# A change to a kernel

A Trainium2 kernel in Tile for eight cores. Each change is traced through the code before it is run; then its result is given, and at the end why.

## The inputs

From the reference program:

~~~python
kernel_name = 'mk_xattn_ffn_d1_seqx_r4_e6dd6f'
~~~

The reference program's inputs, by name, type and shape, before any split over the cores:

~~~text
x: bfloat16 [32, 128, 512]
ctx_2048: bfloat16 [32, 128, 512]
mask_Bx1xSxS_fk0: bfloat16 [32, 1, 128, 128]
L0_xattn_Wq: bfloat16 [512, 512]
L0_xattn_Wk: bfloat16 [512, 512]
L0_xattn_Wv: bfloat16 [512, 512]
L0_xattn_Wo: bfloat16 [512, 512]
L0_xattn_gate: bfloat16 [1, 32, 1, 1]
L0_ffn_router_w: bfloat16 [8, 512]
L0_ffn_w1: bfloat16 [8, 704, 512]
L0_ffn_w2: bfloat16 [8, 512, 352]
~~~

## The kernel

This version passes the check below. Parts that the changes do not touch are left out, as marked.

~~~python
import numpy as np
import ml_dtypes
from contextlib import ExitStack
from concourse import mybir
import concourse.bass as bass
from concourse.replica_groups import get_cc_xor_peer_info
BF = mybir.dt.bfloat16
F32 = mybir.dt.float32
F16 = mybir.dt.float16
ACT = mybir.ActivationFunctionType
ALU = mybir.AluOpType
AX = mybir.AxisListType
ENG = mybir.EngineType
NBLK = 11
NT = 2
T0 = 1
GROUP = [list(range(8))]
ALLC = ("core_a", "core_b", "hbm")
MT = [(0, 128), (128, 128), (256, 96)]
def input_shard_spec():
    return {
        "x": (ALLC, None, None),
        "ctx_2048": (ALLC, None, None),
        "mask_Bx1xSxS_fk0": (ALLC, None, None, None),
        "L0_ffn_w1": (ALLC, None, None),
        "L0_ffn_w2": (ALLC, None, None),
    }
def _consts():
# ... lines 29 to 34 left out
    ident = np.eye(128, dtype=np.float32)
# ... lines 36 to 44 left out
def kernel(tc, ins, outs):
    nc = tc.nc
    x, ctx, mask = ins["x"], ins["ctx_2048"], ins["mask_Bx1xSxS_fk0"]
# ... lines 48 to 53 left out
    with ExitStack() as es:
        P1 = es.enter_context(tc.sbuf_pool(name="const", bufs=1))
        W3 = es.enter_context(tc.sbuf_pool(name="work3", bufs=3))
        ea = ExitStack()
        PA = ea.enter_context(tc.sbuf_pool(name="attn", bufs=1))
        WK = ea.enter_context(tc.sbuf_pool(name="work", bufs=2))
        WT = ea.enter_context(tc.sbuf_pool(name="workt", bufs=3))
        ew = ExitStack()
        PSU = es.enter_context(tc.psum_pool(name="psu", bufs=6))
        PSO = es.enter_context(tc.psum_pool(name="pso", bufs=2))
        def sc():
            return PSU.tile([128, 512], F32, name="sc", tag="u")
        def pm():
            return PSU.tile([128, 512], F32, name="pm", tag="u")
        def pmb():
            return PSU.tile([128, 1024], BF, name="pmb", tag="u")
        xs = PA.tile([128, 4, 512], BF, name="xs")
        cs = PA.tile([128, 4, 512], BF, name="cs")
        wq = PA.tile([128, 4, 512], BF, name="wq")
        wk = PA.tile([128, 4, 512], BF, name="wk")
        wv = PA.tile([128, 4, 512], BF, name="wv")
        wo = PA.tile([128, 4, 512], BF, name="wo")
        ident = P1.tile([128, 128], BF, name="ident")
        gt = PA.tile([128, 32], BF, name="gt")
        rope = PA.tile([128, 4, 16], F32, name="rope")
        ms = PA.tile([128, 4, 128], BF, name="ms")
        PW = ew.enter_context(tc.sbuf_pool(name="wts", bufs=1))
        w1 = PW.tile([128, 6, 512], BF, name="w1")
        w2 = PW.tile([128, 4, 352], BF, name="w2")
        w1d, w2d = ins["L0_ffn_w1"], ins["L0_ffn_w2"]
        wr = lambda n: ins[n].rearrange("(k p) n -> p k n", p=128)
        cst = P1.tile([128, 321], BF, name="cst")
        tri, iota, tri8 = cst[:, 0:128], cst[:, 128:256], cst[:, 256:320]
        tokid = P1.tile([128, NT], F16, name="tokid")
        sel = P1.tile([8, 8, 128], BF, name="sel")
        ones = P1.tile([128, 128], BF, name="ones")
        rw = PW.tile([8, 512], BF, name="rw")
        gts = PA.tile([128, 32], F32, name="gts")
        nc.scalar.preload_act_table_set("exp_and_others")
        ld = nc.sync.dma_start
        ld(xs[:, 0, :], x[0, :, :])
        ld(ident[:], ident_d[:])
        ld(cs[:, 0, :], ctx[0, :, :])
        ld(wk[:], wr("L0_xattn_Wk"))
        ld(wq[:], wr("L0_xattn_Wq"))
        ld(rope[:].rearrange("p a b -> p (a b)"), rope_d[:])
        ld(wv[:], wr("L0_xattn_Wv"))
        ld(xs[:, 1, :], x[1, :, :])
        for g in range(2):
            for m, (o, n) in enumerate(MT):
                ld(w1[:n, g * 3 + m, :], w1d[0, g * 352 + o : g * 352 + o + n, :])
        ld(cs[:, 1, :], ctx[1, :, :])
# ... lines 106 to 115 left out
        NB = 3
        QA, KA, AKA, VA, AVA = [], [], [], [], []
        nhalf = P1.tile([128, 4], F32, name="nhalf")
        nc.gpsimd.memset(nhalf[:], -0.5)
        nc.gpsimd.memset(ones[:], 1.0)
        for i in range(NB):
            if i < 2:
                eng = (nc.vector, nc.gpsimd)[i]
                q = PA.tile([128, 32, 32], BF, name=f"qa{i}")
                k = PA.tile([128, 32, 32], BF, name=f"ka{i}")
                ak = PA.tile([128, 32, 32], BF, name=f"aka{i}")
# ... lines 127 to 131 left out
            v = PA.tile([128, 32, 17], BF, name=f"va{i}")
            nc.gpsimd.memset(v[:, :, 16:17], 1.0)
            av = PA.tile([128, 32, 17], BF, name=f"ava{i}")
            nc.gpsimd.memset(av[:, :, 16:17], 1.0)
            VA.append(v); AVA.append(av)
        x2 = P1.tile([128, 4, 512], F32, name="x2")
        OH = P1.tile([128, 2, 4, 8], BF, name="OH")
        OM = P1.tile([128, 4, 8], BF, name="OM")
        CW = P1.tile([128, 4, 2], F32, name="CW")
        SL = P1.tile([128, 2, NT], mybir.dt.uint32, name="SL")
        h2T3 = P1.tile([128, 4, 128], BF, name="h2T3")
        cwT = P1.tile([8, 128], BF, name="cwT")
        h2d = nc.dram_tensor("h2d", [NT * 128, 512], BF)
        yd = nc.dram_tensor("yd", [NBLK * 128, 512], BF)
        negM = PA.tile([128, 4], F32, name="negM")
        mk = PA.tile([128, 4], BF, name="mk")
        rcs = PA.tile([128, 4, 4, 2, 8], F32, name="rcs")
        def rstd(mv, n):
            v = WK.tile([128, n], F32, name=f"rv{n}")
            y = WK.tile([128, n], F32, name=f"ry{n}")
            nc.gpsimd.tensor_scalar(v[:], mv[:, :, 1], 1e-5, None, ALU.add)
            nc.gpsimd.tensor_tensor(y[:], v[:], nhalf[:, 0:n], ALU.pow)
            return y
        def stats(mv, i, src):
            st = WK.tile([128, 6], F32, name="st")
            nc.vector.bn_stats(st[:], src)
            nc.vector.bn_aggr(mv[:, i, :], st[:])
        def norm(dst, src, mv, rs, i):
            nc.vector.tensor_scalar(dst, src, mv[:, i, 0:1], rs[:, i : i + 1], ALU.subtract, ALU.mult)
        def transpose4(dst, src, eng):
            pt = pmb()
            for k in range(4):
                nc.tensor.transpose(pt[:, k * 128 : k * 128 + 128], src[:, k * 128 : k * 128 + 128], ident[:])
            v = pt[:, :512].rearrange("p (k t) -> p k t", k=4)
            if eng == "act":
                nc.scalar.copy(dst, v)
            else:
                nc.vector.tensor_copy(dst, v)
        def proj(xT, w):
            p = pm()
            for k in range(4):
                nc.tensor.matmul(p[:], xT[:, k, :], w[:, k, :], start=(k == 0), stop=(k == 3))
            return p
        def transposeG(dst, src, g0, g1, eng):
            pt = pmb()
            for g in range(g0, g1):
                nc.tensor.transpose(pt[:, (g - g0) * 128 : (g - g0) * 128 + 128], src[:, g * 4 : g * 4 + 4, :].rearrange("p a b -> p (a b)"), ident[:])
            v = pt[:, : (g1 - g0) * 128].rearrange("p (g t) -> p g t", t=128)
            if eng == "act":
                nc.scalar.copy(dst, v)
            else:
                nc.vector.tensor_copy(dst, v)
        def rope_mul(p, c, s):
            qs = WK.tile([128, 32, 16], BF, name="qs")
            nc.scalar.copy(qs[:].rearrange("p h d -> p (h d)"), p[:])
            t1 = WK.tile([128, 32, 16], BF, name="t1")
            t2 = WK.tile([128, 32, 16], BF, name="t2")
            for hf in range(2):
                nc.gpsimd.tensor_tensor(
                    t2[:, :, hf * 8 : hf * 8 + 8], qs[:, :, (1 - hf) * 8 : (1 - hf) * 8 + 8],
                    rope[:, s : s + 1, hf * 8 : hf * 8 + 8].broadcast_to([128, 32, 8]), ALU.mult)
            nc.gpsimd.tensor_tensor(t1[:], qs[:], rope[:, c : c + 1, :].broadcast_to([128, 32, 16]), ALU.mult)
            return t1, t2
        def masks():
            pt = pmb()
            for b in range(4):
                nc.tensor.transpose(pt[:, b * 128 : b * 128 + 128], ms[:, b, :], ident[:])
            nc.vector.tensor_reduce(mk[:], pt[:, :512].rearrange("p (b q) -> p b q", b=4), AX.X, ALU.max)
            nc.vector.tensor_reduce(negM[:], ms[:], AX.X, ALU.max)
            nc.vector.tensor_scalar(negM[:], negM[:], -1.0, None, ALU.mult)
        state = {}
        hs = PA.tile([128, 4, 512], BF, name="hs")
        def ln1(b):
            yield [f"x{b}"], "D.7 G.7", []
            mv = WK.tile([128, 1, 2], F32, name="mv1")
            stats(mv, 0, xs[:, b, :])
            rs = rstd(mv, 1)
            yield [], "D.32", [f"hs{b}"]
            norm(hs[:, b, :], xs[:, b, :], mv, rs, 0)
        def front(b):
            i = b % NB
            fe, FE = ("act", "A.5") if b < 2 else ("dve", "D.35")
            f8, F8 = ("act", "A.95") if b < 2 else ("dve", "D.6")
            yield [f"c{b}", f"fa{b - 2}", f"fb{b - 3}", f"bk{b - 3}"], "P.27 " + FE, []
            Q, K, AK = QA[b % 2], KA[b % 2], AKA[b % 2]
            hT = WK.tile([128, 4, 128], BF, name="hT")
            cT = WK.tile([128, 4, 128], BF, name="cT")
            KT = WT.tile([128, 2, 8, 128], BF, name="KT")
            QT = WK.tile([128, 8, 128], BF, name="QT")
            QT2 = WT.tile([128, 8, 128], BF, name="QT2")
            state[b] = (KT, QT, QT2)
            transpose4(cT[:], cs[:, b, :], fe)
            yield ["wk"], "P1.05 A.48", []
            p = proj(cT, wk)
            nc.scalar.copy(AK[:, :, 0:16], p[:].rearrange("p (h d) -> p h d", d=16))
            yield [f"hs{b}"], "P.27 A.48", []
            transpose4(hT[:], hs[:, b, :], "act")
            yield ["wq", "rope"], "P1.05 A.48 G2.4", [f"tq{b}"]
            p = proj(hT, wq)
            tq = rope_mul(p, 0, 1)
            yield [], "P.53 " + F8, [f"kt1{b}"]
            transposeG(KT[:, 1, :, :], AK, 0, 8, f8)
            yield [], "P1.05 A.48 G2.4", [f"tk{b}"]
            p = proj(hT, wk)
            tk = rope_mul(p, 2, 3)
            yield ["wv"], "P1.05 A.48", []
            p = proj(hT, wv)
            nc.scalar.copy(VA[i][:, :, 0:16], p[:].rearrange("p (h d) -> p h d", d=16))
            yield [f"tq{b}", f"fb{b - 2}"], "D.34 P.53 D.6", [f"qt{b}"]
            nc.vector.tensor_tensor(Q[:, :, 0:16], tq[0][:], tq[1][:], ALU.add)
            transposeG(QT[:], Q, 0, 8, "dve")
            yield ["wv"], "P1.05 A.48", []
            p = proj(cT, wv)
            nc.scalar.copy(AVA[i][:, :, 0:16], p[:].rearrange("p (h d) -> p h d", d=16))
            yield [f"tk{b}", "mk"], "D.45 P.53 " + F8, [f"fa{b}"]
            nc.vector.tensor_tensor(K[:, :, 0:16], tk[0][:], tk[1][:], ALU.add)
            nc.vector.tensor_copy(K[:, :, 16:17], mk[:, b : b + 1].unsqueeze(2).broadcast_to([128, 32, 1]))
            transposeG(KT[:, 0, :, :], K, 0, 8, f8)
        def rowmax(b):
            yield [f"qt{b}", f"kt1{b}"], "P.35 D1.2", []
            Q = QA[b % 2]
            KT, QT, QT2 = state[b]
            m = WK.tile([128, 8, 4], F32, name="m")
            def smax(j2):
                ts = [sc(), sc()]
                for g in range(8):
                    for dj in range(2):
                        j = j2 + dj
                        nc.tensor.matmul(ts[dj][:, g * 64 : g * 64 + 64], QT[32 * j : 32 * j + 16, g, :],
                                         KT[32 * j : 32 * j + 16, 1, g, 0:64], start=True, stop=True, skip_group_check=True)
                for dj in range(2):
                    nc.vector.tensor_reduce(m[:, :, j2 + dj], ts[dj][:].rearrange("p (a k) -> p a k", a=8), AX.X, ALU.max)
            smax(0)
            yield [], "P.35 D1.6", [f"m0{b}"]
            smax(2)
            nc.vector.tensor_scalar(Q[:, :, 17], m[:].rearrange("p g j -> p (g j)"), -1.0, -60.0, ALU.mult, ALU.add)
            yield [f"m0{b}"], "P.53 D.6", [f"q0{b}", f"q1{b}", f"fb{b}"]
            transposeG(QT2[:], Q, 0, 8, "dve")
        atts = {}
        def back(b):
            yield [f"q0{b}", f"fa{b}", f"bk{b - 1}"], "", []
            i = b % NB
            KT, QT, QT2 = state[b]
            att = WK.tile([128, 512], BF, name="att")
            atts[b] = att
            def scores(u, s):
                ts = [sc(), sc()]
                qq = QT2
                g4, j2 = (u // 2) * 4, (u % 2) * 2
                for a in range(4):
                    for k in range(2):
                        j = j2 + k
                        g = g4 + a
                        c = a * 128
                        nc.tensor.matmul(ts[k][:, c : c + 128], KT[32 * j : 32 * j + 32, s, g, :],
                                         qq[32 * j : 32 * j + 32, g, :], start=True, stop=True, skip_group_check=True)
                ps = []
                for k in range(2):
                    pT = W3.tile([128, 4, 128], BF, name="pT", bufs=4)
                    nc.scalar.activation(pT[:].rearrange("p a k -> p (a k)"), ts[k][:], ACT.Exp,
                                         bias=(negM[:, b : b + 1] if s == 0 else 0.0))
                    ps.append(pT)
                return ps
            def av(O, u, s, ps):
                vv = (VA, AVA)[s][i]
                g4, j2 = (u // 2) * 4, (u % 2) * 2
                for k in range(2):
                    for a in range(4):
                        nc.tensor.matmul(O[:, s, a * 2 + k, :], ps[k][:, a, :], vv[:, (g4 + a) * 4 + j2 + k, :],
                                         start=True, stop=True, skip_group_check=True)
            def finish(O, u):
                g4, j2 = (u // 2) * 4, (u % 2) * 2
                rc = rcs[:, b, u, :, :]
                nc.vector.reciprocal(rc, O[:, :, :, 16])
                rv = rc[:, 1, :].rearrange("p (a k) -> p a k", k=2)
                nc.vector.tensor_tensor(rv, rv, gts[:].rearrange("p (g j) -> p g j", j=4)[:, g4 : g4 + 4, j2 : j2 + 2], ALU.mult)
                o1 = WK.tile([128, 2, 8, 16], F32, name="o1")
                nc.vector.tensor_tensor(o1[:], O[:, :, :, 0:16], rc.unsqueeze(3).broadcast_to([128, 2, 8, 16]), ALU.mult)
                ov_ = att[:].rearrange("p (g j d) -> p g j d", j=4, d=16)[:, g4 : g4 + 4, j2 : j2 + 2, :]
                of = o1[:].rearrange("p s (a k) d -> p s a k d", k=2)
                nc.gpsimd.tensor_tensor(ov_, of[:, 0], of[:, 1], ALU.add)
            units = [(u, s) for u in range(4) for s in range(2)]
            Os, ps = {}, {}
            for n in range(9):
                if n < 8:
                    u, s = units[n]
                    yield [f"q{u // 2}{b}", f"fa{b}", f"bk{b - 1}"], "P.27 A.97", [f"p{b}{n}"]
                    ps[n] = scores(u, s)
                if n > 0:
                    u, s = units[n - 1]
                    g = [f"o{b}"] if n == 8 else []
                    yield [f"p{b}{n - 1}"], "P.24" + (" D.17 D.15 D.4 G.42" if s else ""), g + ([f"bk{b}"] if n == 8 else [])
                    if s == 0:
                        Ot = PSO.tile([128, 512], F32, name="O")
                        Os[u] = Ot[:, :272].rearrange("p (s h d) -> p s h d", s=2, d=17)
                    av(Os[u], u, s, ps[n - 1])
                    if s == 1:
                        finish(Os[u], u)
        def tail(b):
            yield [f"o{b}"], "P.27 A.48", []
            aT = WK.tile([128, 4, 128], BF, name="aT")
            transpose4(aT[:], atts[b], "act")
            yield ["wo"], "P1.05 D.6 D.75 D.15 G.7", [f"r{b}"]
            p = proj(aT, wo)
            nc.vector.tensor_tensor(x2[:, b, :], p[:], xs[:, b, :], ALU.add)
            mv = WK.tile([128, 1, 2], F32, name="mv1")
            stats(mv, 0, x2[:, b, :])
            rs = rstd(mv, 1)
            yield [f"r{b}"], "D.46", [f"h{b}"]
            h2 = WK.tile([128, 512], BF, name="h2")
            norm(h2[:], x2[:, b, :], mv, rs, 0)
            yield [f"h{b}"], "P.27 A.48", []
            sp, ti = T0 <= b < T0 + NT, b - T0
            h2T = h2T3
            if sp:
                nc.sync.dma_start(h2d[ti * 128 : ti * 128 + 128, :], h2[:])
                h2T = WK.tile([128, 4, 128], BF, name="h2T")
            transpose4(h2T[:], h2, "act")
            yield ["rT"], "P.13 D.2 D.2 D.2 A.2", [f"e{b}"]
            p = pm()
            for k in range(4):
                nc.tensor.matmul(p[:, :8], h2T[:, k, :], rT[:, k, :], start=(k == 0), stop=(k == 3))
            lg = WK.tile([128, 8], F32, name="lg")
            nc.vector.tensor_copy(lg[:], p[:, :8])
            tp = WK.tile([128, 8], F32, name="tp")
            nc.vector.max(tp[:], lg[:])
            mi = WK.tile([128, 8], mybir.dt.uint32, name="mi")
            nc.vector.max_index(mi[:], tp[:], lg[:])
            mf = WK.tile([128, 2, 1], F32, name="mf")
            nc.vector.tensor_copy(mf[:, :, 0], mi[:, 0:2])
            dl = WK.tile([128, 1], F32, name="dl")
            nc.vector.tensor_tensor(dl[:], tp[:, 1:2], tp[:, 0:1], ALU.subtract)
            ex = WK.tile([128, 1], F32, name="ex")
            nc.scalar.activation(ex[:], dl[:], ACT.Exp)
            yield [f"e{b}"], "D.25 D.2 D.2 D.2", [f"tl{b}"] if sp else []
            nc.vector.tensor_tensor(OH[:, :, b, :], iota[:, 0:8].unsqueeze(1).broadcast_to([128, 2, 8]), mf[:].broadcast_to([128, 2, 8]), ALU.is_equal)
            if sp:
                nc.vector.tensor_tensor(OM[:, b, :], OH[:, 0, b, :], OH[:, 1, b, :], ALU.add)
            yield [f"e{b}"], "D.25 D.2", [] if sp else [f"tl{b}"]
            nc.vector.tensor_scalar(dl[:], ex[:], 1.0, None, ALU.add)
            nc.vector.reciprocal(CW[:, b, 0:1], dl[:])
            nc.vector.tensor_tensor(CW[:, b, 1:2], ex[:], CW[:, b, 0:1], ALU.mult)
            if not sp:
                cf = WK.tile([128, 8], F32, name="cf")
                cw = WK.tile([128, 8], BF, name="cw")
                nc.vector.tensor_scalar(cf[:], OH[:, 0, b, :], CW[:, b, 0:1], None, ALU.mult)
                nc.vector.scalar_tensor_tensor(cw[:], OH[:, 1, b, :], CW[:, b, 1:2], cf[:], ALU.mult, ALU.add)
                pt = pmb()
                nc.tensor.transpose(pt[:8, :128], cw[:], ident[:])
                nc.vector.tensor_copy(cwT[:], pt[:8, :128])
        tok = dict.fromkeys("x0 x1 x2 x3 c0 c1 c2 c3 wk wq wv wo rope w1 w2 ms gt rw ev".split(), 0)
        for b in range(-4, 0):
            for n in ("fa", "fb", "bk"):
                tok[f"{n}{b}"] = 0
        def run(*streams):
            todo = []
            for si, (g, n, t0, d) in enumerate(streams):
                todo += [(t0 + d * (k + 0.5) / n, si) for k in range(n)]
            todo = [si for _, si in sorted(todo)]
            head = [next(st[0]) for st in streams]
            while todo:
                for k, si in enumerate(todo):
                    if head[si] is None or all(n in tok for n in head[si][0]):
                        break
                todo.pop(k)
                if head[si] is not None:
                    for g in head[si][2]:
                        tok[g] = 0
                    head[si] = next(streams[si][0], None)
            assert all(h is None for h in head)
        mine = PW.tile([128, 4352], BF, name="mine")
        every = P1.tile([128, 8, 4352], BF, name="every")
        rT = PA.tile([128, 4, 8], BF, name="rT")
        def weights():
# ... lines 406 to 424 left out
            yield ["rw"], "P.1 D.1", ["rT"]
            with tc.collective(replica_groups=GROUP, shared_outs=[every[:]], sems=1) as cc:
                (recv,) = cc.sems
                cc.remote_dma_broadcast_einops(every[:], mine[:], remote_sem=recv, repeat="R p f -> S p R f")
                cc.wait_inc(recv, 16, acquire=[every[:]])
            pt = pmb()
            for k in range(4):
                nc.tensor.transpose(pt[:, k * 8 : k * 8 + 8], rw[:, k * 128 : k * 128 + 128], ident[:8, :8])
            nc.vector.tensor_copy(rT[:].rearrange("p k e -> p (k e)"), pt[:, :32])
        def misc():
            yield ["ms"], "P.27 D.6 D.6 D.1", ["mk"]
            masks()
            yield ["gt"], "A.12", []
            nc.scalar.activation(gts[:], gt[:], ACT.Tanh)
            for t in range(NT):
                nc.vector.tensor_scalar(tokid[:, t : t + 1], cst[:, 320:321], 128.0 * t, None, ALU.add)
        ov = xs
        I32, U32 = mybir.dt.int32, mybir.dt.uint32
        regs, idx = {}, {}
        def dispatch():
            yield [f"tl{T0 + t}" for t in range(NT)], "P.2", []
            p = pm()
            for t in range(NT):
                nc.tensor.matmul(p[:, t * 8 : t * 8 + 8], tri, OM[:, T0 + t, :], start=True, stop=(t == 0), skip_group_check=True)
                for u in range(t):
                    nc.tensor.matmul(p[:, t * 8 : t * 8 + 8], ones[:], OM[:, T0 + u, :], start=False, stop=(u == t - 1), skip_group_check=True)
            for t in range(NT):
                nc.tensor.matmul(p[:, NT * 8 : NT * 8 + 8], ones[:], OM[:, T0 + t, :], start=(t == 0), stop=(t == NT - 1), skip_group_check=True)
            rt = PM.tile([128, NT * 8 + 8], F32, name="rt", bufs=1)
            nc.vector.tensor_copy(rt[:], p[:, 0 : NT * 8 + 8])
            rk, tot = rt[:, 0 : NT * 8].rearrange("p (t e) -> p t e", t=NT), rt[:, NT * 8 : NT * 8 + 8]
            nb = PM.tile([128, 1, 8], F32, name="nb", bufs=1)
            nc.vector.tensor_scalar(nb[:, 0, :], tot, 0.5, None, ALU.is_gt)
            g = PM.tile([128, NT, 8], F32, name="g", bufs=1)
            nc.vector.tensor_scalar(g[:], rk, 127.5, None, ALU.is_gt)
            for k in range(1, NT):
                nc.vector.scalar_tensor_tensor(nb[:, 0, :], tot, 128.0 * k + 0.5, nb[:, 0, :], ALU.is_gt, ALU.add)
            bp = PM.tile([128, 2, NT, 8], F32, name="bp", bufs=1)
            for k in range(2, NT):
                nc.vector.scalar_tensor_tensor(g[:], rk, 128.0 * k - 0.5, g[:], ALU.is_gt, ALU.add)
            nc.vector.scalar_tensor_tensor(bp[:, 1, :, :], g[:], -128.0, rk, ALU.mult, ALU.add)
            st8 = PM.tile([128, 8, 8], F32, name="st8", bufs=1)
            nc.vector.tensor_tensor(st8[:], nb[:].broadcast_to([128, 8, 8]), tri8.rearrange("p (a b) -> p a b", a=8), ALU.mult)
            st = PM.tile([128, 1, 8], F32, name="st_", bufs=1)
            nc.vector.tensor_reduce(st[:, 0, :], st8[:], AX.X, ALU.add)
            nc.vector.tensor_tensor(bp[:, 0, :, :], g[:], st[:].broadcast_to([128, NT, 8]), ALU.add)
            pr = PM.tile([128, 2, 2, NT * 8], F32, name="pr", bufs=1)
            for c in range(2):
                nc.vector.tensor_tensor(pr[:, c], bp[:].rearrange("p b t e -> p b (t e)"),
                                        OH[:, c, T0 : T0 + NT, :].rearrange("p t e -> p (t e)").unsqueeze(1).broadcast_to([128, 2, NT * 8]), ALU.mult)
            V = PM.tile([128, 2, 2, NT, 1], F32, name="V", bufs=1)
            nc.vector.tensor_reduce(V[:].rearrange("p c b t o -> p (c b t o)"), pr[:].rearrange("p c b (t e) -> p (c b t) e", e=8), AX.X, ALU.add)
            A = PM.tile([128, 2, NT, 128], F16, name="A", bufs=1)
            B = PM.tile([128, 2, NT, NBLK], F16, name="B", bufs=1)
            for c in range(2):
                nc.vector.tensor_tensor(A[:, c], iota.unsqueeze(1).broadcast_to([128, NT, 128]), V[:, c, 1].broadcast_to([128, NT, 128]), ALU.is_equal)
                nc.vector.tensor_tensor(B[:, c], iota[:, 0:NBLK].unsqueeze(1).broadcast_to([128, NT, NBLK]), V[:, c, 0].broadcast_to([128, NT, NBLK]), ALU.is_equal)
                nc.vector.tensor_tensor(B[:, c], B[:, c], tokid[:].unsqueeze(2).broadcast_to([128, NT, NBLK]), ALU.mult)
            yield [], "P.3 D.2", ["ix"]
            p = pm()
            for c in range(2):
                for t in range(NT):
                    nc.tensor.matmul(p[:, 0:NBLK], A[:, c, t, :], B[:, c, t, :], start=(c + t == 0), stop=(c + t == NT))
            ix = PM.tile([128, NBLK], U32, name="ix", bufs=1)
            nc.vector.tensor_copy(ix[:], p[:, 0:NBLK])
            idx[0] = ix
            en = PM.tile([1, 1, 8], F32, name="en", bufs=1)
            nc.vector.tensor_tensor(en[:, 0, :], st[0:1, 0, :], nb[0:1, 0, :], ALU.add)
            le = PM.tile([1, NBLK, 8], F32, name="le", bufs=1)
            nc.vector.tensor_tensor(le[:], en[:].broadcast_to([1, NBLK, 8]), iota[0:1, 0:NBLK].unsqueeze(2).broadcast_to([1, NBLK, 8]), ALU.is_le)
            eb = PM.tile([1, NBLK], F32, name="eb", bufs=1)
            nc.vector.tensor_reduce(eb[:], le[:], AX.X, ALU.add)
            ei = PM.tile([1, NBLK], I32, name="ei", bufs=1)
            nc.vector.tensor_scalar(ei[:], eb[:], 7.0, None, ALU.min)
            _, rv = nc.values_load_multi_w_load_instructions(
                ei[0:1, :], engines=(ENG.PE,), min_val=0, max_val=7, skip_runtime_bounds_check_because="clamped to 0..7 above")
            regs[0] = rv
            nc.vector.scalar_tensor_tensor(SL[:], V[:, :, 0, :, 0], 128.0, V[:, :, 1, :, 0], ALU.mult, ALU.add)
        def blocks():
            X, XT, G = {}, {}, {}
            def gather(i):
                if i < NBLK:
                    X[i] = PM.tile([128, 512], BF, name="xr", bufs=4)
                    nc.gpsimd.indirect_dma_start(out=X[i][:], out_offset=None, in_=h2d[:, :],
                                                 in_offset=bass.IndirectOffsetOnAxis(ap=idx[0][:, i : i + 1], axis=0))
            def tx(i):
                if i < NBLK:
                    XT[i] = PM.tile([128, 4, 128], BF, name="xT")
                    transpose4(XT[i][:], X[i], "dve")
            yield ["ix"], "", []
            for i in range(4):
                gather(i)
            tx(0)
            for i in range(NBLK + 2):
                yield [], "", ["y"] if i == NBLK + 1 else []
                gather(i + 4)
                tx(i + 1)
                j = i - 2
                if j >= 0:
                    pt = pmb()
                    for m, (o, n) in enumerate(MT):
                        nc.tensor.transpose(pt[:n, m * 128 : m * 128 + 128], G[j][:, o : o + n], ident[:])
                    gT = PM.tile([128, 3, 128], BF, name="gT")
                    nc.vector.tensor_copy(gT[:, 0:2, :], pt[:, 0:256].rearrange("p (m t) -> p m t", m=2))
                    nc.vector.tensor_copy(gT[:96, 2, :], pt[:96, 256:384])
                if i < NBLK:
                    wb = every[:, bass.ds(regs[0][i], 1), :]
                    pg, pu = sc(), sc()
                    for q, p in enumerate((pg, pu)):
                        for k in range(4):
                            o = k * 704 + q * 352
                            nc.tensor.matmul(p[:, :352], XT[i][:, k, :], wb[:, 0, o : o + 352], start=(k == 0), stop=(k == 3))
                    th = PM.tile([128, 352], BF, name="th")
                    nc.scalar.activation(th[:], pg[:, :352], ACT.Tanh, scale=0.5)
                    tg = PM.tile([128, 352], BF, name="tg")
                    nc.vector.scalar_tensor_tensor(tg[:], th[:], 1.0, pg[:, :352], ALU.add, ALU.mult)
                    G[i] = PM.tile([128, 352], BF, name="ga", bufs=3)
                    nc.vector.scalar_tensor_tensor(G[i][:], tg[:], 0.5, pu[:, :352], ALU.mult, ALU.mult)
                if j >= 0:
                    wb = every[:, bass.ds(regs[0][j], 1), :]
                    p = pm()
                    for m, (o, n) in enumerate(MT):
                        nc.tensor.matmul(p[:], gT[:n, m, :], wb[:n, 0, 2816 + m * 512 : 2816 + m * 512 + 512], start=(m == 0), stop=(m == 2))
                    y = PM.tile([128, 512], BF, name="y")
                    nc.scalar.copy(y[:], p[:])
                    nc.sync.dma_start(yd[j * 128 : j * 128 + 128, :], y[:])
        def combine(cc, ov, full):
            yield ["y"], "", []
            ys = {}
            for t in range(NT):
                for c in range(2):
                    ys[t, c] = yc = PM.tile([128, 512], BF, name=f"yc{c}")
                    nc.gpsimd.indirect_dma_start(out=yc[:], out_offset=None, in_=yd[:, :],
                                                 in_offset=bass.IndirectOffsetOnAxis(ap=SL[:, c, t : t + 1], axis=0))
            for t in range(NT):
                b = T0 + t
                yield [], "G2.0 D.6 D.6", [f"mo{b}"]
                for c in range(2):
                    o = x2[:, b, :] if c == 0 else ov[:, b, :]
                    nc.vector.scalar_tensor_tensor(o, ys[t, c][:], CW[:, b, c : c + 1], x2[:, b, :], ALU.mult, ALU.add)
                send_chunk(tc, cc, b, full, ov, outv)
        def dense(t, cc, ov, full):
            for e in range(8):
                yield ["ev", f"tl{t}"], "", []
                if e == 0:
                    acts = PM.tile([128, 24, 128], BF, name="acts", bufs=1)
                ew1 = every[:, e, 0:2816].rearrange("p (k c) -> p k c", k=4)
                p = pm()
                nc.tensor.matmul(p[:, :128], sel[:, e, :], cwT[:], start=True, stop=True)
                cb = W3.tile([128, 128], BF, name="cb")
                nc.scalar.copy(cb[:], p[:, :128])
                for m, (o, n) in enumerate(MT):
                    yield [], "", []
                    pg = pm()
                    for q in range(2):
                        for k in range(4):
                            nc.tensor.matmul(pg[:n, q * 128 : q * 128 + 128], ew1[:, k, q * 352 + o : q * 352 + o + n], h2T3[:, k, :],
                                             start=(k == 0), stop=(k == 3), skip_group_check=True)
                    th = W3.tile([128, 128], BF, name="thd")
                    nc.scalar.activation(th[:n, :], pg[:n, 0:128], ACT.Tanh, scale=0.5)
                    tg = W3.tile([128, 128], BF, name="tgd")
                    nc.vector.scalar_tensor_tensor(tg[:n, :], th[:n, :], 1.0, pg[:n, 0:128], ALU.add, ALU.mult)
                    tu = W3.tile([128, 128], BF, name="tud")
                    nc.vector.tensor_tensor(tu[:n, :], tg[:n, :], pg[:n, 128:256], ALU.mult)
                    nc.gpsimd.tensor_tensor(acts[:n, e * 3 + m, :], tu[:n, :], cb[:n, :], ALU.mult)
            yield [], "", []
            p = PSO.tile([128, 512], F32, name="O")
            for e in range(8):
                ew2 = every[:, e, 2816:4352].rearrange("p (m c) -> p m c", m=3)
                for m, (o, n) in enumerate(MT):
                    nc.tensor.matmul(p[:], acts[:n, e * 3 + m, :], ew2[:n, m, :],
                                     start=(e == 0 and m == 0), stop=(e == 7 and m == 2))
            nc.vector.tensor_tensor(ov[:, t, :], p[:], x2[:, t, :], ALU.add)
            send_chunk(tc, cc, t, full, ov, outv)
        run((ln1(0), 2, 0, 0.01), (front(0), 10, 0.02, 0.7), (ln1(1), 2, 0.1, 0.3), (misc(), 2, 0.35, 0.1), (weights(), 8, 0.3, 0.7), (rowmax(0), 3, 0.7, 0.6),
            (front(1), 10, 0.5, 0.8))
        ew.close()
        PM = ea.enter_context(tc.sbuf_pool(name="moe", bufs=2))
        full = nc.dram_tensor("full_d", [4, 8, 128, 512], BF)[:, :, :, :]
        outv = out.rearrange("(r t) p n -> t r p n", r=8)
        with tc.collective(replica_groups=GROUP, shared_outs=[full], sems=4) as cc:
            run((back(0), 18, 1.4, 1), (rowmax(1), 3, 1.4, 0.8), (ln1(2), 2, 1.2, 0.3), (front(2), 10, 1.5, 0.8), (back(1), 18, 2.4, 1), (rowmax(2), 3, 2.4, 0.8),
                (ln1(3), 2, 1.9, 0.3), (front(3), 10, 2.4, 0.9), (tail(0), 7, 2.45, 0.6), (back(2), 18, 3.4, 1), (rowmax(3), 3, 3.3, 0.8), (tail(1), 7, 3.45, 0.5),
                (dense(0, cc, ov, full), 33, 3.3, 1.7), (back(3), 18, 4.3, 1), (tail(2), 7, 4.4, 0.6), (dispatch(), 2, 5.0, 0.1))
            with tc.manual_schedule(engines={ENG.PE, ENG.Activation, ENG.DVE, ENG.Pool}):
                run((tail(3), 7, 0, 0.5), (blocks(), NBLK + 3, 0.03, 1), (combine(cc, ov, full), 3, 1.02, 0.6), (dense(3, cc, ov, full), 33, 1.04, 1))
        ea.close()
def send_chunk(tc, cc, t, full, ov, outv):
    nc = tc.nc
    for arm in tc.SwitchCoreId([ENG.Pool, ENG.SP], n=128):
        r = arm.logical % 8
        if r != 0:
            pi = get_cc_xor_peer_info(arm.logical, r, node_id_4=arm.node_id_4)
            cc.remote_dma(full[t, r, :, :], ov[:, t, :], remote_sem=cc.sems[t], pid=pi.peer_pid,
                          routing_id=pi.peer_routing_id, dma_engine_mask=pi.peer_dma_mask)
        else:
            if t == 0:
                cc.wait_entry_barrier(synchronizes=[full])
            total = 0
            for p in range(1, 8):
                pi = get_cc_xor_peer_info(arm.logical + p, p, node_id_4=arm.node_id_4)
                total += bin(pi.peer_dma_mask).count("1")
            cc.wait_inc(cc.sems[t], total, acquire=[full])
            nc.sync.dma_start(outv[t, 0, :, :], ov[:, t, :])
            nc.sync.dma_start(outv[t, 1:8, :, :], full[t, 1:8, :, :])
~~~

## The check

Each version is built for the chip and then run in the instruction-level simulator with its race detector on. The run must end, and the outputs must be finite and agree with the reference within bounds. A version can fail by a data race, a semaphore race, a deadlock, NaN or inf, wrong values, a read of memory that it has not written, or a refusal by the build. The simulator fills memory that was never written with NaN and refuses most reads of bytes that still belong to an earlier tile. Tile gives a tile its slot at its first write; tiles of one tag take their slots in the order in which the code first writes them, while other ready work may be reordered; a deadlock over slots is found when the kernel is built.

## Change 1, to the kernel above

~~~diff
--- before.py
+++ after.py
@@ -12,6 +12,7 @@
 AX = mybir.AxisListType
 ENG = mybir.EngineType
 NBLK = 11
+SUM_HI, SUM_LO = 1e30, 1e-33
 NT = 2
 T0 = 1
 GROUP = [list(range(8))]
@@ -88,7 +89,7 @@
         sel = P1.tile([8, 8, 128], BF, name="sel")
         ones = P1.tile([128, 128], BF, name="ones")
         rw = PW.tile([8, 512], BF, name="rw")
-        gts = PA.tile([128, 32], F32, name="gts")
+        gts = PA.tile([128, 4, 2, 8], F32, name="gts")
         nc.scalar.preload_act_table_set("exp_and_others")
         ld = nc.sync.dma_start
         ld(xs[:, 0, :], x[0, :, :])
@@ -146,6 +147,8 @@
         negM = PA.tile([128, 4], F32, name="negM")
         mk = PA.tile([128, 4], BF, name="mk")
         rcs = PA.tile([128, 4, 4, 2, 8], F32, name="rcs")
+        fl = PA.tile([128, 4, 2], F32, name="fl")
+        bad = PA.tile([128, 1], F32, name="bad")
         def rstd(mv, n):
             v = WK.tile([128, n], F32, name=f"rv{n}")
             y = WK.tile([128, n], F32, name=f"ry{n}")
@@ -199,6 +202,10 @@
             nc.vector.tensor_reduce(mk[:], pt[:, :512].rearrange("p (b q) -> p b q", b=4), AX.X, ALU.max)
             nc.vector.tensor_reduce(negM[:], ms[:], AX.X, ALU.max)
             nc.vector.tensor_scalar(negM[:], negM[:], -1.0, None, ALU.mult)
+            mn = WK.tile([128, 4], F32, name="mn")
+            nc.vector.tensor_reduce(mn[:], pt[:, :512].rearrange("p (b q) -> p b q", b=4), AX.X, ALU.min)
+            nc.vector.tensor_tensor(mn[:], mk[:], mn[:], ALU.is_gt)
+            nc.vector.tensor_reduce(bad[:], mn[:], AX.X, ALU.add)
         state = {}
         hs = PA.tile([128, 4, 512], BF, name="hs")
         def ln1(b):
@@ -267,13 +274,12 @@
             nc.vector.tensor_scalar(Q[:, :, 17], m[:].rearrange("p g j -> p (g j)"), -1.0, -60.0, ALU.mult, ALU.add)
             yield [f"m0{b}"], "P.53 D.6", [f"q0{b}", f"q1{b}", f"fb{b}"]
             transposeG(QT2[:], Q, 0, 8, "dve")
-        atts = {}
+        att4 = PA.tile([128, 4, 512], BF, name="att4")
         def back(b):
             yield [f"q0{b}", f"fa{b}", f"bk{b - 1}"], "", []
             i = b % NB
             KT, QT, QT2 = state[b]
-            att = WK.tile([128, 512], BF, name="att")
-            atts[b] = att
+            att = att4[:, b]
             def scores(u, s):
                 ts = [sc(), sc()]
                 qq = QT2
@@ -303,11 +309,11 @@
                 g4, j2 = (u // 2) * 4, (u % 2) * 2
                 rc = rcs[:, b, u, :, :]
                 nc.vector.reciprocal(rc, O[:, :, :, 16])
-                rv = rc[:, 1, :].rearrange("p (a k) -> p a k", k=2)
-                nc.vector.tensor_tensor(rv, rv, gts[:].rearrange("p (g j) -> p g j", j=4)[:, g4 : g4 + 4, j2 : j2 + 2], ALU.mult)
+                rg = WK.tile([128, 2, 8], F32, name="rg")
+                nc.vector.tensor_tensor(rg[:], rc, gts[:, u], ALU.mult)
                 o1 = WK.tile([128, 2, 8, 16], F32, name="o1")
-                nc.vector.tensor_tensor(o1[:], O[:, :, :, 0:16], rc.unsqueeze(3).broadcast_to([128, 2, 8, 16]), ALU.mult)
-                ov_ = att[:].rearrange("p (g j d) -> p g j d", j=4, d=16)[:, g4 : g4 + 4, j2 : j2 + 2, :]
+                nc.vector.tensor_tensor(o1[:], O[:, :, :, 0:16], rg[:].unsqueeze(3).broadcast_to([128, 2, 8, 16]), ALU.mult)
+                ov_ = att.rearrange("p (g j d) -> p g j d", j=4, d=16)[:, g4 : g4 + 4, j2 : j2 + 2, :]
                 of = o1[:].rearrange("p s (a k) d -> p s a k d", k=2)
                 nc.gpsimd.tensor_tensor(ov_, of[:, 0], of[:, 1], ALU.add)
             units = [(u, s) for u in range(4) for s in range(2)]
@@ -327,10 +333,15 @@
                     av(Os[u], u, s, ps[n - 1])
                     if s == 1:
                         finish(Os[u], u)
+            r2 = rcs[:, b].rearrange("p u s h -> p (u s h)")
+            nc.vector.tensor_reduce(fl[:, b, 0:1], r2, AX.X, ALU.max)
+            nc.vector.tensor_reduce(fl[:, b, 1:2], r2, AX.X, ALU.min)
+            nc.vector.scalar_tensor_tensor(bad[:], fl[:, b, 0:1], SUM_HI, bad[:], ALU.is_gt, ALU.add)
+            nc.vector.scalar_tensor_tensor(bad[:], fl[:, b, 1:2], SUM_LO, bad[:], ALU.is_lt, ALU.add)
         def tail(b):
             yield [f"o{b}"], "P.27 A.48", []
             aT = WK.tile([128, 4, 128], BF, name="aT")
-            transpose4(aT[:], atts[b], "act")
+            transpose4(aT[:], att4[:, b], "act")
             yield ["wo"], "P1.05 D.6 D.75 D.15 G.7", [f"r{b}"]
             p = proj(aT, wo)
             nc.vector.tensor_tensor(x2[:, b, :], p[:], xs[:, b, :], ALU.add)
@@ -435,12 +446,18 @@
             yield ["ms"], "P.27 D.6 D.6 D.1", ["mk"]
             masks()
             yield ["gt"], "A.12", []
-            nc.scalar.activation(gts[:], gt[:], ACT.Tanh)
+            nc.gpsimd.memset(gts[:], 1.0)
+            for u in range(4):
+                g4, j2 = (u // 2) * 4, (u % 2) * 2
+                nc.scalar.activation(gts[:, u, 1, :].rearrange("p (a k) -> p a k", k=2),
+                                     gt[:].rearrange("p (g j) -> p g j", j=4)[:, g4 : g4 + 4, j2 : j2 + 2], ACT.Tanh)
             for t in range(NT):
                 nc.vector.tensor_scalar(tokid[:, t : t + 1], cst[:, 320:321], 128.0 * t, None, ALU.add)
         ov = xs
         I32, U32 = mybir.dt.int32, mybir.dt.uint32
         regs, idx = {}, {}
+        onef = P1.tile([128, 1], F32, name="onef")
+        nc.gpsimd.memset(onef[:], 1.0)
         def dispatch():
             yield [f"tl{T0 + t}" for t in range(NT)], "P.2", []
             p = pm()
@@ -485,20 +502,14 @@
             for c in range(2):
                 for t in range(NT):
                     nc.tensor.matmul(p[:, 0:NBLK], A[:, c, t, :], B[:, c, t, :], start=(c + t == 0), stop=(c + t == NT))
-            ix = PM.tile([128, NBLK], U32, name="ix", bufs=1)
-            nc.vector.tensor_copy(ix[:], p[:, 0:NBLK])
-            idx[0] = ix
+            nc.vector.tensor_copy(idx[0][:], p[:, 0:NBLK])
             en = PM.tile([1, 1, 8], F32, name="en", bufs=1)
             nc.vector.tensor_tensor(en[:, 0, :], st[0:1, 0, :], nb[0:1, 0, :], ALU.add)
             le = PM.tile([1, NBLK, 8], F32, name="le", bufs=1)
             nc.vector.tensor_tensor(le[:], en[:].broadcast_to([1, NBLK, 8]), iota[0:1, 0:NBLK].unsqueeze(2).broadcast_to([1, NBLK, 8]), ALU.is_le)
             eb = PM.tile([1, NBLK], F32, name="eb", bufs=1)
             nc.vector.tensor_reduce(eb[:], le[:], AX.X, ALU.add)
-            ei = PM.tile([1, NBLK], I32, name="ei", bufs=1)
             nc.vector.tensor_scalar(ei[:], eb[:], 7.0, None, ALU.min)
-            _, rv = nc.values_load_multi_w_load_instructions(
-                ei[0:1, :], engines=(ENG.PE,), min_val=0, max_val=7, skip_runtime_bounds_check_because="clamped to 0..7 above")
-            regs[0] = rv
             nc.vector.scalar_tensor_tensor(SL[:], V[:, :, 0, :, 0], 128.0, V[:, :, 1, :, 0], ALU.mult, ALU.add)
         def blocks():
             X, XT, G = {}, {}, {}
@@ -548,7 +559,7 @@
                     y = PM.tile([128, 512], BF, name="y")
                     nc.scalar.copy(y[:], p[:])
                     nc.sync.dma_start(yd[j * 128 : j * 128 + 128, :], y[:])
-        def combine(cc, ov, full):
+        def combine():
             yield ["y"], "", []
             ys = {}
             for t in range(NT):
@@ -562,19 +573,17 @@
                 for c in range(2):
                     o = x2[:, b, :] if c == 0 else ov[:, b, :]
                     nc.vector.scalar_tensor_tensor(o, ys[t, c][:], CW[:, b, c : c + 1], x2[:, b, :], ALU.mult, ALU.add)
-                send_chunk(tc, cc, b, full, ov, outv)
-        def dense(t, cc, ov, full):
+                send_chunk(tc, cc, b, b, 0, 512, full, ov, outv)
+        def dense1(t):
             for e in range(8):
                 yield ["ev", f"tl{t}"], "", []
-                if e == 0:
-                    acts = PM.tile([128, 24, 128], BF, name="acts", bufs=1)
                 ew1 = every[:, e, 0:2816].rearrange("p (k c) -> p k c", k=4)
                 p = pm()
                 nc.tensor.matmul(p[:, :128], sel[:, e, :], cwT[:], start=True, stop=True)
                 cb = W3.tile([128, 128], BF, name="cb")
                 nc.scalar.copy(cb[:], p[:, :128])
                 for m, (o, n) in enumerate(MT):
-                    yield [], "", []
+                    yield [], "", [f"ac{t}"] if (e, m) == (7, 2) else []
                     pg = pm()
                     for q in range(2):
                         for k in range(4):
@@ -587,43 +596,135 @@
                     tu = W3.tile([128, 128], BF, name="tud")
                     nc.vector.tensor_tensor(tu[:n, :], tg[:n, :], pg[:n, 128:256], ALU.mult)
                     nc.gpsimd.tensor_tensor(acts[:n, e * 3 + m, :], tu[:n, :], cb[:n, :], ALU.mult)
-            yield [], "", []
-            p = PSO.tile([128, 512], F32, name="O")
-            for e in range(8):
-                ew2 = every[:, e, 2816:4352].rearrange("p (m c) -> p m c", m=3)
-                for m, (o, n) in enumerate(MT):
-                    nc.tensor.matmul(p[:], acts[:n, e * 3 + m, :], ew2[:n, m, :],
-                                     start=(e == 0 and m == 0), stop=(e == 7 and m == 2))
-            nc.vector.tensor_tensor(ov[:, t, :], p[:], x2[:, t, :], ALU.add)
-            send_chunk(tc, cc, t, full, ov, outv)
+        def dense2(t, ch, splits):
+            w = 512 // splits
+            for i in range(splits):
+                yield [f"ac{t}"], "", []
+                p = PSO.tile([128, 512], F32, name="O")
+                for e in range(8):
+                    ew2 = every[:, e, 2816:4352].rearrange("p (m c) -> p m c", m=3)
+                    for m, (o, n) in enumerate(MT):
+                        nc.tensor.matmul(p[:, :w], acts[:n, e * 3 + m, :], ew2[:n, m, i * w : i * w + w],
+                                         start=(e == 0 and m == 0), stop=(e == 7 and m == 2))
+                nc.vector.tensor_tensor(ov[:, t, i * w : i * w + w], p[:, :w], x2[:, t, i * w : i * w + w], ALU.add)
+                send_chunk(tc, cc, ch + i, t, i * w, w, full, ov, outv)
+        def exact(b):
+            Q, K, AK, V, AV = QA[0], KA[0], AKA[0], VA[0], AVA[0]
+            hT = WK.tile([128, 4, 128], BF, name="hT")
+            cT = WK.tile([128, 4, 128], BF, name="cT")
+            KT = WT.tile([128, 2, 8, 128], BF, name="KT")
+            QT = WK.tile([128, 8, 128], BF, name="QT")
+            QT2 = WT.tile([128, 8, 128], BF, name="QT2")
+            transpose4(hT[:], hs[:, b, :], "act")
+            transpose4(cT[:], cs[:, b, :], "act")
+            for dst, c in ((Q, 0), (K, 2)):
+                t1, t2 = rope_mul(proj(hT, wq if c == 0 else wk), c, c + 1)
+                nc.vector.tensor_tensor(dst[:, :, 0:16], t1[:], t2[:], ALU.add)
+            for dst, xT, w in ((AK, cT, wk), (V, hT, wv), (AV, cT, wv)):
+                p = proj(xT, w)
+                nc.scalar.copy(dst[:, :, 0:16], p[:].rearrange("p (h d) -> p h d", d=16))
+            transposeG(KT[:, 0, :, :], K, 0, 8, "dve")
+            transposeG(KT[:, 1, :, :], AK, 0, 8, "dve")
+            transposeG(QT[:], Q, 0, 8, "dve")
+            m = WK.tile([128, 2, 32], F32, name="mx")
+            for s in range(2):
+                for g4 in range(0, 8, 4):
+                    for j in range(4):
+                        t = sc()
+                        tv = t[:].rearrange("p (a k) -> p a k", a=4)
+                        if s == 0:
+                            nc.tensor.matmul(tv, ident[:], ms[:, b : b + 1, :].broadcast_to([128, 4, 128]), start=True, stop=False, skip_group_check=True)
+                        for a in range(4):
+                            nc.tensor.matmul(t[:, a * 128 : a * 128 + 128], QT[32 * j : 32 * j + 16, g4 + a, :], KT[32 * j : 32 * j + 16, s, g4 + a, :],
+                                             start=(s == 1), stop=True, skip_group_check=True)
+                        nc.vector.tensor_reduce(m[:, s].rearrange("p (g j) -> p g j", j=4)[:, g4 : g4 + 4, j], tv, AX.X, ALU.max)
+            nc.vector.tensor_scalar(m[:], m[:], -1.0, None, ALU.mult)
+            pc = WK.tile([128, 2, 32], BF, name="pc")
+            for i in range(3):
+                nc.vector.tensor_copy(pc[:], m[:])
+                nc.vector.tensor_tensor(m[:], m[:], pc[:], ALU.subtract)
+                for s in range(2):
+                    nc.vector.tensor_copy(Q[:, :, 16 + 3 * s + i], pc[:, s, :])
+            transposeG(QT2[:], Q, 0, 8, "dve")
+            for u in range(4):
+                g4, j2 = (u // 2) * 4, (u % 2) * 2
+                Ot = PSO.tile([128, 512], F32, name="O")
+                O = Ot[:, :272].rearrange("p (s h d) -> p s h d", s=2, d=17)
+                for s in range(2):
+                    for k in range(2):
+                        j = j2 + k
+                        t = sc()
+                        if s == 0:
+                            nc.tensor.matmul(t[:].rearrange("p (a k) -> p a k", a=4), ms[:, b, :], ident[:].unsqueeze(1).broadcast_to([128, 4, 128]),
+                                             start=True, stop=False, skip_group_check=True)
+                        for a in range(4):
+                            nc.tensor.matmul(t[:, a * 128 : a * 128 + 128], KT[32 * j : 32 * j + 32, s, g4 + a, :], QT2[32 * j : 32 * j + 32, g4 + a, :],
+                                             start=(s == 1), stop=True, skip_group_check=True)
+                        pT = W3.tile([128, 4, 128], BF, name="pT", bufs=4)
+                        nc.scalar.activation(pT[:].rearrange("p a k -> p (a k)"), t[:], ACT.Exp)
+                        for a in range(4):
+                            nc.tensor.matmul(O[:, s, a * 2 + k, :], pT[:, a, :], (V, AV)[s][:, (g4 + a) * 4 + j, :], start=True, stop=True, skip_group_check=True)
+                rg = WK.tile([128, 2, 8], F32, name="rg")
+                nc.vector.reciprocal(rg[:], O[:, :, :, 16])
+                nc.vector.tensor_tensor(rg[:], rg[:], gts[:, u], ALU.mult)
+                o1 = WK.tile([128, 2, 8, 16], F32, name="o1")
+                nc.vector.tensor_tensor(o1[:], O[:, :, :, 0:16], rg[:].unsqueeze(3).broadcast_to([128, 2, 8, 16]), ALU.mult)
+                ov_ = att4[:, b].rearrange("p (g j d) -> p g j d", j=4, d=16)[:, g4 : g4 + 4, j2 : j2 + 2, :]
+                of = o1[:].rearrange("p s (a k) d -> p s a k d", k=2)
+                nc.gpsimd.tensor_tensor(ov_, of[:, 0], of[:, 1], ALU.add)
+        def fallback():
+            p = pm()
+            nc.tensor.matmul(p[0:1, 0:1], bad[:], onef[:], start=True, stop=True)
+            bi = PM.tile([1, 1], I32, name="bi", bufs=1)
+            nc.vector.tensor_copy(bi[:], p[0:1, 0:1])
+            flag = nc.values_load(bi[0:1, 0:1], engines=(ENG.PE, ENG.Activation, ENG.DVE, ENG.Pool, ENG.SP), min_val=0, max_val=65535,
+                                  skip_runtime_bounds_check_because="a count of at most 128 * 12 rows")
+            with tc.If(flag > 0):
+                for z in (QA[0], KA[0], AKA[0]):
+                    nc.vector.memset(z[:].rearrange("p a b -> p (a b)").bitcast(F32), 0.0)
+                nc.vector.memset(KA[0][:, :, 16:19], 1.0)
+                nc.vector.memset(AKA[0][:, :, 19:22], 1.0)
+                for b in range(4):
+                    exact(b)
+                for g in [tail(b) for b in range(3)] + [dense1(0), dispatch()]:
+                    for _ in g:
+                        pass
         run((ln1(0), 2, 0, 0.01), (front(0), 10, 0.02, 0.7), (ln1(1), 2, 0.1, 0.3), (misc(), 2, 0.35, 0.1), (weights(), 8, 0.3, 0.7), (rowmax(0), 3, 0.7, 0.6),
             (front(1), 10, 0.5, 0.8))
         ew.close()
         PM = ea.enter_context(tc.sbuf_pool(name="moe", bufs=2))
+        acts = PM.tile([128, 24, 128], BF, name="acts", bufs=1)
+        idx[0] = PM.tile([128, NBLK], U32, name="ix", bufs=1)
+        ei = PM.tile([1, NBLK], I32, name="ei", bufs=1)
         full = nc.dram_tensor("full_d", [4, 8, 128, 512], BF)[:, :, :, :]
         outv = out.rearrange("(r t) p n -> t r p n", r=8)
-        with tc.collective(replica_groups=GROUP, shared_outs=[full], sems=4) as cc:
+        with tc.collective(replica_groups=GROUP, shared_outs=[full], sems=5) as cc:
             run((back(0), 18, 1.4, 1), (rowmax(1), 3, 1.4, 0.8), (ln1(2), 2, 1.2, 0.3), (front(2), 10, 1.5, 0.8), (back(1), 18, 2.4, 1), (rowmax(2), 3, 2.4, 0.8),
                 (ln1(3), 2, 1.9, 0.3), (front(3), 10, 2.4, 0.9), (tail(0), 7, 2.45, 0.6), (back(2), 18, 3.4, 1), (rowmax(3), 3, 3.3, 0.8), (tail(1), 7, 3.45, 0.5),
-                (dense(0, cc, ov, full), 33, 3.3, 1.7), (back(3), 18, 4.3, 1), (tail(2), 7, 4.4, 0.6), (dispatch(), 2, 5.0, 0.1))
+                (dense1(0), 32, 3.3, 1.7), (back(3), 18, 4.3, 1), (tail(2), 7, 4.4, 0.6), (dispatch(), 2, 5.0, 0.1))
+            fallback()
             with tc.manual_schedule(engines={ENG.PE, ENG.Activation, ENG.DVE, ENG.Pool}):
-                run((tail(3), 7, 0, 0.5), (blocks(), NBLK + 3, 0.03, 1), (combine(cc, ov, full), 3, 1.02, 0.6), (dense(3, cc, ov, full), 33, 1.04, 1))
+                _, regs[0] = nc.values_load_multi_w_load_instructions(
+                    ei[0:1, :], engines=(ENG.PE,), min_val=0, max_val=7, skip_runtime_bounds_check_because="clamped to 0..7")
+                run((tail(3), 7, -0.01, 0.5), (blocks(), NBLK + 3, -0.03, 1), (dense2(0, 0, 1), 1, 0.001, 0.001), (combine(), 3, 1.02, 0.6), (dense1(3), 32, 1.04, 1))
+                run((dense2(3, 3, 2), 2, 0, 1))
         ea.close()
-def send_chunk(tc, cc, t, full, ov, outv):
+def send_chunk(tc, cc, ch, t, c0, w, full, ov, outv):
     nc = tc.nc
+    cols = slice(c0, c0 + w)
     for arm in tc.SwitchCoreId([ENG.Pool, ENG.SP], n=128):
         r = arm.logical % 8
         if r != 0:
             pi = get_cc_xor_peer_info(arm.logical, r, node_id_4=arm.node_id_4)
-            cc.remote_dma(full[t, r, :, :], ov[:, t, :], remote_sem=cc.sems[t], pid=pi.peer_pid,
+            cc.remote_dma(full[t, r, :, cols], ov[:, t, cols], remote_sem=cc.sems[ch], pid=pi.peer_pid,
                           routing_id=pi.peer_routing_id, dma_engine_mask=pi.peer_dma_mask)
         else:
-            if t == 0:
+            if ch == 0:
                 cc.wait_entry_barrier(synchronizes=[full])
             total = 0
             for p in range(1, 8):
                 pi = get_cc_xor_peer_info(arm.logical + p, p, node_id_4=arm.node_id_4)
                 total += bin(pi.peer_dma_mask).count("1")
-            cc.wait_inc(cc.sems[t], total, acquire=[full])
-            nc.sync.dma_start(outv[t, 0, :, :], ov[:, t, :])
-            nc.sync.dma_start(outv[t, 1:8, :, :], full[t, 1:8, :, :])
+            cc.wait_inc(cc.sems[ch], total, acquire=[full])
+            nc.sync.dma_start(outv[t, 0, :, cols], ov[:, t, cols])
+            nc.sync.dma_start(outv[t, 1:8, :, cols], full[t, 1:8, :, cols])
~~~

### Trace

1. Hunks in order.
- Constants `SUM_HI, SUM_LO`.
- `gts` grows to `[128, 4, 2, 8]` F32.
- New PA tiles `fl`, `bad`.
- `masks` adds WK tile `mn` and writes `bad`.
- WK `att` becomes PA `att4`.
- `finish` multiplies into a new WK tile `rg`.
- `back` ends with two reduces over `rcs[:, b]` and two adds to `bad`.
- `tail` reads `att4`.
- `misc` writes `gts` by memset and four Tanh.
- `onef` is new in P1.
- `dispatch` writes the outer `idx[0]` and `ei`; the register load leaves it.
- `dense` splits into `dense1` and `dense2`.
- `exact` and `fallback` are new (WK `mx`, `pc`; PM `bi`).
- The PM pool gets early `acts`, `ix`, `ei`.
- Semaphores go from 4 to 5, and `send_chunk` takes a chunk number and a column range.

2. Does `gts` hold every value that is read? `nc.gpsimd.memset(gts[:], 1.0)` covers both `s` rows, then Tanh overwrites row 1 for u = 0..3. For u = 3, g4 = 4 and j2 = 2, the same slice that `finish` used before. `misc()` is in the first run, ahead of every `back`. Row 0 multiplies by 1, row 1 by the gate, so the product is unchanged.

3. Is `bad` written before it is accumulated? `nc.vector.tensor_reduce(bad[:], mn[:], AX.X, ALU.add)` writes all 128 rows in `misc`. `fl[:, b, 0:1]` and `fl[:, b, 1:2]` are written just before use. `r2` covers the 64 reciprocals of `rcs[:, b]`; four calls of `finish` fill u = 0..3 before it. The reciprocal stays raw because the gate goes to `rg`, so its sign does not disturb the limits. For s = 1 the bias of -60 gives sums near 1e-26 and reciprocals near 1e26, inside 1e-33..1e30 for ordinary scores.

4. Stream counts. `dense1` yields 8 * (1 + 3) = 32; `dense2(0, 0, 1)` once; `dense2(3, 3, 2)` twice; `combine` 1 + 2 = 3. Each agrees with its `run` entry. `ac0` is granted at (7, 2) of `dense1(0)`, before the manual section.

5. Could `dense1(3)` overwrite `acts` before `dense2(0)` reads it? `dense2(0)` is placed at 0.001 + 0.0005 = 0.0015, ahead of the first `blocks` step at -0.03 + 0.0357 = 0.0057; `dense1(3)` starts near 1.04. The PE reads are written first, and Tile orders the later Pool write behind them. Partitions 96..127 at m = 2 are never read, since `acts[:n, ...]` has n = 96.

6. Chunks: 0 from `dense2(0)`, 1 and 2 from `combine`, 3 and 4 from `dense2(3, 3, 2)`. Five semaphores, each with one wait. Chunk 0 comes first and carries the barrier. Columns for i = 0 and 1 are 0..255 and 256..511, on both the remote write and the output copy.

7. Does `fallback` find its inputs intact? `tail` adds `xs[:, b, :]`, and `ov = xs`. Every write to `ov` now comes after `fallback()`, because `dense2(0)` moved into the manual section. `hs`, `cs`, `ms` and the four attention weights are PA tiles with no later writer before it.

8. Matmuls in `exact`. For s = 0 the mask matmul covers all 512 columns with `start=True`, and four row-tile matmuls with `start=False` add to it. For s = 1 each one starts on its own 128 columns and nothing accumulates afterwards. The Trainium skill's PSUM page says a first matmul clears the written bits of the whole bank, not its data; that does no harm here. Each `t` uses a single j, so two different 32-row tiles never share that bank. Q columns 16..18 meet ones in K, 19..21 meet ones in AK, and the rest is zeroed.

9. Flag: `bad` and `onef` are F32, the product is one PSUM element, copied to I32 `bi`, then loaded on five engines. `bi` is written before the load. The operands are legal.

10. Space. Several tiles grew, so is the total near the limit? Bytes per partition, slots rounded to 32. P1: ident 256, cst 672, tokid 32, sel 2048, ones 256, nhalf 32, x2 8192, OH 128, OM 64, CW 32, SL 32, h2T3 1024, cwT 256, every 69632, onef 32: 82688. W3: pT 4 * 1024, four others 3 * 256 each: 7168. Running 89856.

11. PA: six 4096 tiles 24576; gt 64, rope 256, ms 1024, gts 256; six Q/K/AK tiles of 2048 = 12288; six V tiles of 1088 = 6528; negM 32, mk 32, rcs 1024, fl 32, bad 32, hs 4096, att4 4096, rT 64: 54400. Running 144256.

12. WK per slot: eight 1024 tiles qs, t1, t2, hT, cT, o1, aT, h2, plus h2T, make nine = 9216; QT 2048; m 128; rg 64; mx 256; pc 128; thirteen 32-byte tiles (rv1, ry1, st, mv1, lg, tp, mi, mf, dl, ex, cf, cw, mn) 416. Sum 12256, two slots 24512. WT: 3 * 4096 + 3 * 2048 = 18432. Running 187200.

13. PM, after `ew.close()`: acts 6144; ix 64, ei 64, rt 96, nb 32, g 64, bp 128, st8 256, st_ 32, pr 256, V 32, A 1024, B 96, en 32, le 352, eb 64, bi 32 = 2624; xr 4096, xT 2048, gT 1536, th 1408, tg 1408, ga 2112, y 2048, yc0 and yc1 4096. Sum 27520. Total 214720.

14. The Trainium skill's SBUF page gives 224 KiB less a 16 KiB descriptor scratch, about 208 KiB or 212992 bytes. The total exceeds this by 1728. The growth is att4 4096 less the old `att` 2048, WK 960, gts 128, fl and bad 64, onef 32, bi 32: 3264. The earlier version comes to 211456, which fits with 1536 left. Dropping all rounding saves only about 700 bytes, so the excess remains. `att4` and the four new WK tags are what cross the limit.

15. Could freed tiles cover it? PW (w1 6144, w2 4 * 352 * 2 = 2816, rw 1024, mine 8704) is already closed and replaced by PM, and `ea` keeps PA, WK, WT and PM open together. Left-out parts (`_consts`, `weights`, some loads) can only add tiles. How exactly the allocator counts slots, and the exact scratch size, are not printed, so this is strong but not absolute.

16. Weighing: tokens, semaphores, reuse of `acts` and the residual in `xs` all close. The one fault found is the SBUF total while the PM pool is open, met at build before anything runs. The forecast is that the build refuses for lack of space. If the allocator has a little more room, the riskiest access is the `xs` read in the fallback, which closes through the moved `dense2`.

Verdict before the run: the build refuses it (chance of passing: 42 in 100).

### Result

The version was refused by the build.

~~~text
ValueError: Not enough space for pool "moe" with 26.875 kb per partition, max_allocated=0 in MemoryType.SB. There was 25.03125 kb per partition left
Pool allocated at kernel.py:752
~~~

## Trying a fix

Steps 13 and 14 found it: pool "moe" needs 26.875 kb, the 27520 bytes of step 13, but 25.03125 kb is left, 1888 bytes too few. The `yc0` and `yc1` tiles can take the four `xr` slots, idle once `combine` starts; that returns 4096 bytes.

~~~diff
--- before.py
+++ after.py
@@ -565,5 +565,5 @@
             for t in range(NT):
                 for c in range(2):
-                    ys[t, c] = yc = PM.tile([128, 512], BF, name=f"yc{c}")
+                    ys[t, c] = yc = PM.tile([128, 512], BF, name="xr", bufs=4)
                     nc.gpsimd.indirect_dma_start(out=yc[:], out_offset=None, in_=yd[:, :],
                                                  in_offset=bass.IndirectOffsetOnAxis(ap=SL[:, c, t : t + 1], axis=0))
~~~

The pool falls to 23424 bytes, 22.875 kb, leaving 2208 spare. `combine` holds exactly four tiles and waits for token `y`, after every `gather` and `tx` has been written, so no slot wait can close a cycle. Shapes and dtypes match. The remaining risk is a second fault hidden by the refusal, most likely in the `tc.If` body or the mask matmuls of `exact`; it weighs substantially. Chance of passing: 62 in 100.

The patched version passed the check.

The run confirms that the space shortage was the only fault the check met; the patched version was not run on a chip. The patch cures the fault for the check and keeps the whole change. It gives up the separate `yc` slots. The shared slots order nothing new: each gather in `combine` reads all of `yd`, so it already waits for the last block's store, which follows every read of `xr`.

## Why change 1 failed

The message gives the rule: a pool must fit whole in what remains. `PM` opens after `ew.close()`, while the const, work3, attn, work and workt pools still hold their space.

Before the change the pool fitted with 1376 bytes spare, the shortfall taken from step 14's growth of 3264. The net 2048 of `att4` alone exceeds that.

On a chip. The build refuses this version, so no program exists and nothing reaches a chip.

The trace in hindsight. The forecast was right, and by the right cause. Steps 10 to 14 decided it.

Step 14 is false in two figures: "exceeds this by 1728" is 1888 by the message, and "fits with 1536 left" is 1376 once the growth is taken off. The printed tiles recount to step 12's 187200, so 160 bytes lie in left-out lines or in the exact limit; no printed line says which.

Step 15's "can only add tiles" was a guess about left-out lines. The result settles the open doubt of steps 14 and 15, slot counting and scratch size, in favour of a refusal. The trace named no second fault, and the patched version met none in the check.

To carry over. When a change adds or enlarges tiles, or turns a rotating tile into a persistent one, total the pools open together at each pool's creation, counting each tag once per slot.
